# A change to a kernel

A Trainium2 kernel in raw Bass. Each change is traced through the code before it is run; then its result is given, and at the end why.

## The inputs

From the reference program:

~~~python
kernel_name = 'mk_dlrm_tower_d1_rec_r8_4e91fe'
~~~

The reference program's inputs, by name, type and shape:

~~~text
dense_ctx: float32 [512, 16]
ids: int32 [512, 39]
tbl_0: float32 [125000, 16]
tbl_1: float32 [1250, 16]
tbl_2: float32 [1000, 16]
tbl_3: float32 [1000, 16]
tbl_4: float32 [1250, 16]
tbl_5: float32 [12500, 16]
tbl_6: float32 [12500, 16]
tbl_7: float32 [1250, 16]
tbl_8: float32 [1000, 16]
tbl_9: float32 [1250, 16]
tbl_10: float32 [1000, 16]
tbl_11: float32 [1000, 16]
tbl_12: float32 [1000, 16]
tbl_13: float32 [12500, 16]
tbl_14: float32 [12500, 16]
tbl_15: float32 [1000, 16]
tbl_16: float32 [1000, 16]
tbl_17: float32 [1250, 16]
tbl_18: float32 [12500, 16]
tbl_19: float32 [125000, 16]
tbl_20: float32 [1250, 16]
tbl_21: float32 [1250, 16]
tbl_22: float32 [12500, 16]
tbl_23: float32 [12500, 16]
tbl_24: float32 [125000, 16]
tbl_25: float32 [1000, 16]
tbl_26: float32 [1000, 16]
tbl_27: float32 [1250, 16]
tbl_28: float32 [12500, 16]
tbl_29: float32 [125000, 16]
tbl_30: float32 [1250, 16]
tbl_31: float32 [1250, 16]
tbl_32: float32 [12500, 16]
tbl_33: float32 [125000, 16]
tbl_34: float32 [125000, 16]
tbl_35: float32 [12500, 16]
tbl_36: float32 [125000, 16]
tbl_37: float32 [125000, 16]
tbl_38: float32 [1000, 16]
W_top1: float32 [400, 512]
b_top1: float32 [512]
W_top2: float32 [512, 256]
b_top2: float32 [256]
W_top3: float32 [256, 1]
L0_rec_w0: float32 [1521, 128]
L0_rec_w1: float32 [4992, 128]
L0_rec_w2: float32 [4992, 128]
L0_rec_b0: float32 [128]
L0_rec_b1: float32 [128]
L0_rec_b2: float32 [128]
~~~

## The kernel

This version passes the check below.

~~~python
from contextlib import ExitStack
import concourse.bass as bass
from concourse import mybir
ALU = mybir.AluOpType
ACT = mybir.ActivationFunctionType
F32 = mybir.dt.float32
I32 = mybir.dt.int32
AX_X = mybir.AxisListType.X
P = 128
BATCH = 512
FIELDS = 39
EMB = 16
UNITS = 128
LAYERS = 3
TILE_B = 32
TILES = BATCH // TILE_B
N = TILE_B * EMB
H = N // 2
GROUP = P // TILE_B
GROUPS = -(-FIELDS // GROUP)
LAST_GROUP = FIELDS - GROUP * (GROUPS - 1)
SHIFTS = FIELDS // 2 + 1
PER_STEP = 3
STEPS0 = -(-SHIFTS // PER_STEP)
WIDE = FIELDS * PER_STEP
XT_ROWS = FIELDS + STEPS0 * PER_STEP - 1
LOADS0 = [(0, 2), (2, 4), (4, 6), (6, 7)]
PAIRS = 14
PAIR_GROUPS = -(-PAIRS // GROUP)
PLAIN_IN = [2, 0, 3, 0, 0, 0, 0, 3, 0, 0, 3]
def pair_fields(p):
    q, j = p // 2, 2 * (p % 2)
    return [(2 * GROUP * q + j + r, 2 * GROUP * q + GROUP + j + r) for r in range(2)]
def chunks():
    out, p = [], 0
    paired = [m for p in range(PAIRS // 2) for ab in pair_fields(p) for m in ab]
    plain = [m for m in range(FIELDS) if m not in paired]
    for n in PLAIN_IN:
        out.append(("D", plain[0], n) if n else ("P", p, 4))
        plain, p = plain[n:], p + (not n)
    return out
CHUNKS = chunks()
NCH = len(CHUNKS)
XB_ROW = [sum(n for _, _, n in CHUNKS[:c]) for c in range(NCH + 1)]
def chunk_of(row):
    return next(c for c in range(NCH) if XB_ROW[c + 1] > row)
PADS_AT = next(c for c in range(chunk_of(4), NCH) if CHUNKS[c][0] == "P")
FIRST_P = PLAIN_IN.index(0)
LAST_P = NCH - 1 - PLAIN_IN[::-1].index(0)
NP = PAIRS // 2
GATHERS_AFTER = {(1, LAST_P): (0, 7), (2, 6): (7, 8), (2, LAST_P): (8, 10)}
STEPS = 2 * NCH
PAIR_CHUNKS = [(k, c) for k in (1, 2) for c in range(NCH) if CHUNKS[c][0] == "P"]
T2_LATER = {(1, 5): 0, (1, 6): 1}
VECTOR_T2 = [kc for kc in PAIR_CHUNKS if kc in T2_LATER]
POOL_T2 = [kc for kc in PAIR_CHUNKS if kc not in T2_LATER]
RING = 14
RING_AT = [1, 3, 7, 10, 1, 5, 10, 0, 4, 8, 5, 1, 3, 7, 10, 0, 5, 9, 0, 3, 7, 11]
def ring_back(s):
    n = CHUNKS[s % NCH][2]
    for d in range(1, STEPS + 1):
        r = (s - d) % STEPS
        if RING_AT[r] < RING_AT[s] + n and RING_AT[s] < RING_AT[r] + CHUNKS[r % NCH][2]:
            return d
RING_BACK = [ring_back(s) for s in range(STEPS)]
SUM_SLOTS = 2
QUADS = [q for q in ((0, PAIRS // GROUP, GROUP), (PAIRS // GROUP, 1, PAIRS % GROUP)) if q[2]]
LEFT, RIGHT = slice(0, UNITS // 2), slice(UNITS // 2, UNITS)
N1, N2 = slice(0, H), slice(H, N)
PIECE = 3
TOP1, TOP2 = 512, 256
DENSE = 16
DENSE_AT = 32
Y_AT = 32
def build(nc, ids_in, base_in, masks_in, table, xt, xq, dense_t, w0a, w0b, w1, w2, b0, b1, b2,
          wt1, bt1, wt2, bt2, wt3, out):
    ctx = ExitStack()
    with ctx:
        def sb(name, shape, dt=F32):
            return ctx.enter_context(nc.sbuf_tensor(name, shape, dt))
        def pb(name):
            return ctx.enter_context(nc.psum_tensor(name, [P, N], F32))
        def sem(name):
            return ctx.enter_context(nc.semaphore(name))
        ids_sb = sb("ids_sb", [P, TILES * GROUPS], I32)
        base_sb = sb("base_sb", [P, GROUPS], I32)
        rows_of = sb("rows_of", [P, GROUPS], I32)
        masks = sb("masks", [P, 2])
        gathered = sb("gathered", [P, GROUPS, EMB])
        masked = sb("masked", [P, PAIR_GROUPS, EMB])
        mixed = sb("mixed", [P, PAIR_GROUPS, EMB])
        x3 = sb("x3", [WIDE, N])
        xr = sb("xr", [WIDE, STEPS0, N])
        xb = sb("xb", [P, FIELDS, N])
        z = sb("z", [P, RING, N])
        sums = sb("sums", [P, SUM_SLOTS, 3, 2, H])
        w0_sb = sb("w0_sb", [WIDE, STEPS0, UNITS])
        w_sb = [None, sb("w1_sb", [P, FIELDS, UNITS]), sb("w2_sb", [P, FIELDS, UNITS])]
        s_sb = [None, sb("s1_sb", [P, 3, PAIRS, UNITS // 2]), sb("s2_sb", [P, 3, PAIRS, UNITS // 2])]
        bias = sb("bias", [P, LAYERS])
        ones = sb("ones", [P, UNITS // 2])
        traw0 = sb("traw0", [P, N])
        raw12 = sb("raw12", [P, N])
        sq = sb("sq", [P, 2, N])
        v = sb("v", [P, N])
        cross = sb("cross", [P, N])
        ssum = sb("ssum", [P, LAYERS, TILE_B])
        inv = sb("inv", [P, LAYERS, TILE_B])
        rnorm = sb("rnorm", [P, LAYERS, TILE_B])
        feat = sb("feat", [P, TILES + LAYERS - 1, LAYERS, TILE_B])
        bt1_sb = sb("bt1_sb", [P, TOP1 // P])
        bt2_sb = sb("bt2_sb", [P, TOP2 // P])
        wt3_sb = sb("wt3_sb", [P, TOP2 // P])
        warm = sb("warm", [P, 1])
        w0m = z[0:WIDE, 0:2, :].rearrange("p a n -> p (a n)")[:, 0:STEPS0 * UNITS].rearrange(
            "p (k o) -> p k o", k=STEPS0)
        wt1_sb, wt1d_sb, dense_sb = xb[:, 0:3, :], xb[:, 3, 0:P], xb[:, 4, :]
        wt2_sb = xb[:, 5:7, :].rearrange("p a n -> p (a n)").rearrange("p (k o) -> p k o", o=TOP2)
        h1, h2 = z[:, 0:4, :], z[:, 4:6, :]
        y_sb = traw0[:, 0:P]
        acc0 = pb("acc0")
        acc = [None, pb("acc1"), pb("acc2")]
        mix_ps = pb("mix_ps")
        p7_ps = pb("p7_ps")
        t_ps = [pb("t0_ps"), pb("t1_ps")]
        nrm_ps = pb("nrm_ps")
        nrm, root, prod, half, dsum = (
            nrm_ps[:, r * LAYERS * TILE_B:(r + 1) * LAYERS * TILE_B].rearrange("p (k b) -> p k b", k=LAYERS)
            for r in range(5))
        dsum_alone = t_ps[1][:, 0:LAYERS * TILE_B].rearrange("p (k b) -> p k b", k=LAYERS)
        b11_ps = [None, acc0[:, :], t_ps[0][:, :]]
        h1_ps = [acc0, acc[1], mix_ps, p7_ps]
        ids_loaded, masks_loaded = sem("ids_loaded"), sem("masks_loaded")
        rows_ready, rows_seen = sem("rows_ready"), sem("rows_seen")
        rows_gathered, last_gathered = sem("rows_gathered"), sem("last_gathered")
        mixed_step, mixed_ready = sem("mixed_step"), sem("mixed_ready")
        xt_written, xq_written = sem("xt_written"), sem("xq_written")
        w0a_loaded, w0b_loaded = sem("w0a_loaded"), sem("w0b_loaded")
        w_loaded = [None, sem("w1_loaded"), sem("w2_loaded")]
        bias_loaded, small_loaded = sem("bias_loaded"), sem("small_loaded")
        w0_ready = sem("w0_ready")
        s_step = [None, sem("s1_step"), sem("s2_step")]
        ones_ready, pads_ready = sem("ones_ready"), sem("pads_ready")
        x3_loaded, x3_copied = sem("x3_loaded"), sem("x3_copied")
        xr_loaded = [sem(f"xr_loaded{g}") for g in range(len(LOADS0))]
        xb_loaded = [sem(f"xb_loaded{c}") for c in range(NCH)]
        z0_ready = sem("z0_ready")
        z_ready, z_used = sem("z_ready"), sem("z_used")
        b11_copied, vector_t2, pool_t2, t41_ready = sem("b11_copied"), sem("vector_t2"), sem("pool_t2"), sem("t41_ready")
        acc0_ready = sem("acc0_ready")
        cross_ready, p1_ready, u2_ready = sem("cross_ready"), sem("p1_ready"), sem("u2_ready")
        v_step, v_used = sem("v_step"), sem("v_used")
        scaled_ready = sem("scaled_ready")
        scaled1_ready, raw1_ready = sem("scaled1_ready"), sem("raw1_ready")
        t1_ready, t0_ready = sem("t1_ready"), sem("t0_ready")
        sq_ready = [sem(f"sq_ready{k}") for k in range(LAYERS)]
        raw_ready = [sem("raw_ready0"), None, sem("raw_ready2")]
        ssum_ready = [sem(f"ssum_ready{k}") for k in range(LAYERS)]
        dsum_ready = sem("dsum_ready")
        nrm_ready, root_ready = sem("nrm_ready"), sem("root_ready")
        norm_step = sem("norm_step")
        feat_ready = sem("feat_ready")
        h1_acc, h1_ready = sem("h1_acc"), sem("h1_ready")
        h2_acc, h2_ready = sem("h2_acc"), sem("h2_ready")
        y_acc, y_ready, y_written = sem("y_acc"), sem("y_ready"), sem("y_written")
        def at_first(i):
            return isinstance(i, int) and i == 0
        def chunks_to(i, k, c):
            return STEPS * i + (k - 1) * NCH + c + 1
        def mix_no(i, k):
            return 2 * i + k - 1
        def t2_count(i, k, c):
            mine = VECTOR_T2 if (k, c) in T2_LATER else POOL_T2
            return len(mine) * i + mine.index((k, c)) + 1
        def t41_count(i, k, c):
            return len(PAIR_CHUNKS) * i + PAIR_CHUNKS.index((k, c)) + 1
        def wait_slot(engine, i, k, c):
            n = PAIR_CHUNKS.index((k, c))
            kk, cc = PAIR_CHUNKS[n - SUM_SLOTS]
            if n >= SUM_SLOTS:
                engine.wait_ge(z_used, chunks_to(i, kk, cc))
            elif not at_first(i):
                engine.wait_ge(z_used, chunks_to(i - 1, kk, cc))
        def layers_of(first=False, last=False):
            return (1 if last else 0), (2 if first else 3)
        def load_x(engine, i):
            blk = xt[bass.ds(i, 1), :, :].rearrange("a m n -> (a m) n")
            src = bass.AP(blk.tensor, blk.offset, [[N, FIELDS], [0, PER_STEP], [1, N]])
            engine.dma_start(x3[:, :], src).then_inc(x3_loaded, 16)
        def load_shifted(engine, i, g):
            k0, k1 = LOADS0[g]
            blk = xt[bass.ds(i, 1), :, :].rearrange("a m n -> (a m) n")
            src = bass.AP(blk.tensor, blk.offset + k0 * N, [[N, FIELDS], [STEPS0 * N, PER_STEP], [1, (k1 - k0) * N]])
            engine.dma_start(xr[:, k0:k1, :].rearrange("p k n -> p (k n)"), src).then_inc(xr_loaded[g], 16)
        def write_rows(engine, i):
            def write(first, g0, g1, fields=GROUP):
                blk = xt[bass.ds(i, 1), first:first + (g1 - g0 - 1) * GROUP + fields, :].rearrange(
                    "a (g f) (b d) -> (a f b) g d", f=fields, d=EMB)
                engine.dma_start(blk, gathered[0:fields * TILE_B, g0:g1, :]).then_inc(xt_written, 16)
            engine.wait_ge(rows_gathered, 16 * (GROUPS - 1) * (i + 1))
            write(0, 0, GROUPS - 1)
            write(FIELDS, 0, (XT_ROWS - FIELDS) // GROUP)
            engine.wait_ge(last_gathered, 16 * (i + 1))
            write((GROUPS - 1) * GROUP, GROUPS - 1, GROUPS, LAST_GROUP)
        block = ctx.enter_context(nc.Block())
        @block.gpsimd
        def _(pool):
            nc.gpsimd.memset(ones[:, :], 1.0).then_inc(ones_ready, 1)
            pool.wait_ge(ids_loaded, 32)
            def gather(i, groups):
                if groups[0] == 0:
                    if not at_first(i):
                        pool.wait_ge(xt_written, 48 * i)
                        pool.wait_ge(mixed_ready, i)
                    nc.gpsimd.tensor_tensor(rows_of[:, :], ids_sb[:, bass.ts(i, GROUPS)], base_sb[:, :],
                                            ALU.add).then_inc(rows_ready, 1)
                    pool.wait_ge(rows_ready, i + 1)
                    pool.sem_inc(rows_seen, 1)
                for g in groups:
                    n = P if g < GROUPS - 1 else LAST_GROUP * TILE_B
                    nc.gpsimd.indirect_dma_start(
                        gathered[0:n, g, :], None, table[:, :],
                        bass.IndirectOffsetOnAxis(rows_of[0:n, g:g + 1], 0)
                        ).then_inc(rows_gathered if g < GROUPS - 1 else last_gathered, 16)
            def over_row(x):
                return x.rearrange("p (a b) -> p a b", a=1).broadcast_to([P, PAIR_GROUPS, EMB])
            def mix_rows(i):
                both = gathered[:, 0:2 * PAIR_GROUPS, :].rearrange("p (q s) d -> p q s d", s=2)
                pool.wait_ge(rows_gathered, 16 * (GROUPS - 1) * (i + 1))
                if at_first(i):
                    pool.wait_ge(masks_loaded, 16)
                else:
                    pool.wait_ge(xq_written, 16 * i)
                nc.gpsimd.tensor_tensor(masked[:, :, :], both[:, :, 1, :], over_row(masks[:, 1:2]),
                                        ALU.mult).then_inc(mixed_step, 1)
                nc.gpsimd.tensor_tensor(mixed[:, :, :], both[:, :, 0, :], over_row(masks[:, 0:1]),
                                        ALU.mult).then_inc(mixed_step, 1)
                pool.wait_ge(mixed_step, 2 * i + 2)
                nc.gpsimd.tensor_tensor(mixed[:, :, :], mixed[:, :, :], masked[:, :, :],
                                        ALU.add).then_inc(mixed_ready, 1)
            def pair_sums(i, k, c):
                p = CHUNKS[c][1]
                at = RING_AT[(k - 1) * NCH + c]
                n = (k - 1) * NP + p
                b11, t3 = z[:, at:at + 2, N1], z[:, at:at + 2, N2]
                b2 = z[:, at + 2:at + 4, :].rearrange("p r (h n) -> p h r n", h=2)
                t2, t41 = sums[:, n % SUM_SLOTS, 0, :, :], sums[:, n % SUM_SLOTS, 1:3, :, :]
                wait_slot(pool, i, k, c)
                if (k, c) in T2_LATER:
                    pool.wait_ge(vector_t2, t2_count(i, k, c))
                else:
                    pool.wait_ge(z_ready, chunks_to(i, k, c))
                    nc.gpsimd.tensor_tensor(t2, t3, b11, ALU.add).then_inc(pool_t2, 1)
                    pool.wait_ge(pool_t2, t2_count(i, k, c))
                t2_twice = t2.rearrange("p (a r) n -> p a r n", a=1).broadcast_to([P, 2, 2, H])
                nc.gpsimd.tensor_tensor(t41, b2, t2_twice, ALU.subtract).then_inc(t41_ready, 1)
            def tile(i, mix=True, gathers=True, last=False):
                for k in (1, 2):
                    for c in range(NCH):
                        if CHUNKS[c][0] == "D":
                            continue
                        pair_sums(i, k, c)
                        if k == 1 and c == FIRST_P and mix:
                            mix_rows(i + 1)
                        if gathers and (k, c) in GATHERS_AFTER:
                            gather(i + 2, range(*GATHERS_AFTER[k, c]))
                        if k == 2 and c == PADS_AT and last:
                            nc.gpsimd.memset(xb[:, 3:5, :], 0.0).then_inc(pads_ready, 1)
            gather(0, range(GROUPS))
            mix_rows(0)
            pool.wait_ge(xr_loaded[0], 16)
            gather(1, range(GROUPS))
            tile(0)
            with pool.Fori(1, TILES - 2) as i:
                tile(i)
            tile(TILES - 2, gathers=False)
            tile(TILES - 1, mix=False, gathers=False, last=True)
        @block.sync
        def _(sp):
            def load_weights(k, w):
                sp.dma_start(w_sb[k][:, :, :].rearrange("p (g f) o -> p g (f o)", f=PIECE),
                             w.rearrange("g p c -> p g c")).then_inc(w_loaded[k], 16)
            sp.dma_start(ids_sb[:, :], ids_in).then_inc(ids_loaded, 16)
            sp.dma_start(base_sb[:, :], base_in).then_inc(ids_loaded, 16)
            sp.dma_start(masks[:, :], masks_in).then_inc(masks_loaded, 16)
            sp.dma_start(w0m, w0b).then_inc(w0b_loaded, 16)
            sp.dma_start(w0_sb[:, :, :], w0a).then_inc(w0a_loaded, 16)
            load_weights(1, w1)
            load_weights(2, w2)
            def write_mixed(i):
                sp.wait_ge(mixed_ready, i + 1)
                blk = xq[bass.ds(i, 1), :, :].rearrange("a m n -> (a m) n")
                sp.dma_start(blk.rearrange("(q f) (b d) -> (f b) q d", f=GROUP, d=EMB),
                             mixed[:, :, :]).then_inc(xq_written, 16)
            def load_layer0(i):
                load_x(sp, i)
                for g in range(len(LOADS0)):
                    load_shifted(sp, i, g)
            def load_rows(c, blk, first, rows, at):
                src = blk[first:first + rows, :].rearrange("m n -> (m n)")
                sp.dma_start(xb[:, at:at + rows, :].rearrange("p m n -> p (m n)"),
                             bass.AP(src.tensor, src.offset, [[0, P], [1, rows * N]])).then_inc(xb_loaded[c], 16)
            def load_chunk(i, c):
                t, d, rows = CHUNKS[c]
                plain = xt[bass.ds(i, 1), :, :].rearrange("a m n -> (a m) n")
                mix = xq[bass.ds(i, 1), :, :].rearrange("a m n -> (a m) n")
                if t == "D":
                    load_rows(c, plain, d, rows, XB_ROW[c])
                else:
                    load_rows(c, mix, 2 * d, 2, XB_ROW[c])
                    load_rows(c, plain, pair_fields(d)[0][1], 2, XB_ROW[c] + 2)
            write_mixed(0)
            sp.wait_ge(xt_written, 48)
            for g in range(len(LOADS0)):
                load_shifted(sp, 0, g)
            sp.wait_ge(xq_written, 16)
            for g in range(len(LOADS0)):
                sp.wait_ge(xr_loaded[g], 16)
            for c in range(NCH):
                load_chunk(0, c)
                if c == NCH // 2:
                    write_rows(sp, 1)
            sp.wait_ge(xt_written, 96)
            sp.wait_ge(acc0_ready, 1)
            load_layer0(1)
            write_mixed(1)
            def load_fields(i):
                sp.wait_ge(xq_written, 16 * (i + 1))
                for c in range(NCH):
                    sp.wait_ge(z_ready, chunks_to(i - 1, 2, c))
                    load_chunk(i, c)
            with sp.Fori(1, TILES - 1) as i:
                load_fields(i)
                write_rows(sp, i + 1)
                write_mixed(i + 1)
                sp.wait_ge(xt_written, 48 * (i + 2))
                sp.wait_ge(acc0_ready, i + 1)
                load_layer0(i + 1)
            load_fields(TILES - 1)
            sp.wait_ge(z_ready, chunks_to(TILES - 1, 2, chunk_of(2)))
            sp.dma_start(wt1_sb, wt1[0:LAYERS * P, :].rearrange("(k p) o -> p k o", p=P)
                         ).then_inc(small_loaded, 16)
            sp.wait_ge(z_ready, chunks_to(TILES - 1, 2, chunk_of(6)))
            sp.dma_start(wt2_sb, wt2.rearrange("(k p) o -> p k o", p=P)).then_inc(small_loaded, 16)
            sp.wait_ge(pads_ready, 1)
            for j in range(TOP1 // P):
                r = slice(j * DENSE_AT, j * DENSE_AT + DENSE)
                sp.dma_start(wt1d_sb[r, :], wt1[LAYERS * P:LAYERS * P + DENSE, j * P:(j + 1) * P]
                             ).then_inc(small_loaded, 16)
                sp.dma_start(dense_sb[r, :], dense_t).then_inc(small_loaded, 16)
            sp.wait_ge(y_ready, 1)
            sp.dma_start(out.rearrange("(g n) a -> g (n a)", n=P),
                         traw0[0:P:Y_AT, 0:P]).then_inc(y_written, 16)
            sp.wait_ge(y_written, 16)
        @block.scalar
        def _(act):
            for k, b in enumerate((b0, b1, b2)):
                act.dma_start(bias[:, k:k + 1], b.rearrange("(p a) -> p a", a=1)).then_inc(bias_loaded, 16)
            act.wait_ge(ones_ready, 1)
            nc.scalar.activation(warm[:, :], ones[:, 0:1], ACT.Sqrt)
            act.wait_ge(bias_loaded, 48)
            write_rows(act, 0)
            act.wait_ge(xt_written, 48)
            load_x(act, 0)
            def evacuate0(i):
                act.wait_ge(acc0_ready, i + 1)
                if not at_first(i):
                    act.wait_ge(t0_ready, i)
                    act.wait_ge(feat_ready, i)
                if at_first(i):
                    nc.scalar.activation(t_ps[0][:, :], acc0[:, :], ACT.Identity, bias=bias[:, 0:1]).then_inc(t0_ready, 1)
                nc.scalar.activation(sq[:, 0, :], acc0[:, :], ACT.Square, bias=bias[:, 0:1]).then_inc(sq_ready[0], 1)
                nc.scalar.activation(traw0[:, :], acc0[:, :], ACT.Identity,
                                     bias=bias[:, 0:1]).then_inc(raw_ready[0], 1)
            def copy_x(i):
                act.wait_ge(x3_loaded, 16 * (i + 1))
                if isinstance(i, int) and i == 1:
                    act.wait_ge(feat_ready, 1)
                else:
                    act.wait_ge(z_ready, STEPS * (i - 1))
                nc.scalar.copy(t_ps[1][0:WIDE, :], x3[:, :]).then_inc(x3_copied, 1)
            def copy_b11(i, k):
                for c in range(NCH):
                    if (k, c) in T2_LATER:
                        act.wait_ge(z_ready, chunks_to(i, k, c))
                        if not at_first(i) or t2_count(0, k, c) > 1:
                            act.wait_ge(vector_t2, t2_count(i, k, c) - 1)
                        at = RING_AT[(k - 1) * NCH + c]
                        nc.scalar.copy(b11_ps[k].rearrange("p (r n) -> p r n", r=2), z[:, at:at + 2, N1]
                                       ).then_inc(b11_copied, 1)
            def carry(i, k):
                n = mix_no(i, k)
                act.wait_ge(z_used, chunks_to(i, k, LAST_P))
                if not (at_first(i) and k == 1):
                    act.wait_ge(v_step, 5 * n)
                    act.wait_ge(v_used, n)
                nc.scalar.copy(cross[RIGHT, N2], mix_ps[LEFT, N2]).then_inc(cross_ready, 1)
                nc.scalar.copy(p7_ps[RIGHT, N2], mix_ps[LEFT, N1]).then_inc(cross_ready, 1)
                act.wait_ge(v_step, 5 * n + 2)
                nc.scalar.copy(cross[LEFT, N1], cross[RIGHT, N2]).then_inc(u2_ready, 1)
                nc.scalar.copy(v[LEFT, N1], mix_ps[RIGHT, N1]).then_inc(p1_ready, 1)
            def evacuate1(i, last=False):
                if not last:
                    act.wait_ge(z0_ready, len(LOADS0) * (i + 2))
                if at_first(i):
                    act.wait_ge(scaled1_ready, 1)
                    nc.scalar.activation(t_ps[1][:, :], raw12[:, :], ACT.Identity, bias=bias[:, 1:2]).then_inc(t1_ready, 1)
                    nc.scalar.activation(sq[:, 1, :], raw12[:, :], ACT.Square, bias=bias[:, 1:2]).then_inc(sq_ready[1], 1)
                    nc.scalar.activation(raw12[:, :], raw12[:, :], ACT.Identity, bias=bias[:, 1:2]).then_inc(raw1_ready, 1)
                    return
                act.wait_ge(v_used, mix_no(i, 1) + 1)
                nc.scalar.copy(t_ps[1][:, :], raw12[:, :]).then_inc(t1_ready, 1)
                act.wait_ge(ssum_ready[2], i)
                nc.scalar.activation(sq[:, 1, :], raw12[:, :], ACT.Square).then_inc(sq_ready[1], 1)
            def evacuate2(i):
                act.wait_ge(scaled_ready, i + 1)
                act.wait_ge(ssum_ready[1], i + 1)
                nc.scalar.activation(sq[:, 1, :], raw12[:, :], ACT.Square, bias=bias[:, 2:3]).then_inc(sq_ready[2], 1)
                nc.scalar.activation(raw12[:, :], raw12[:, :], ACT.Identity,
                                     bias=bias[:, 2:3]).then_inc(raw_ready[2], 1)
            def square_root(event, k0, k1):
                act.wait_ge(nrm_ready, event + 1)
                nc.scalar.activation(root[:, k0:k1, :], nrm[:, k0:k1, :], ACT.Sqrt).then_inc(root_ready, 1)
            def tile(i, first=False, last=False):
                if not first:
                    carry(i - 1, 2)
                    evacuate2(i - 1)
                copy_b11(i, 1)
                if not last:
                    copy_x(i + 1)
                carry(i, 1)
                evacuate1(i, last)
                if not last:
                    evacuate0(i + 1)
                copy_b11(i, 2)
                square_root(i + 1, *layers_of(first, last))
            evacuate0(0)
            square_root(0, 0, 1)
            tile(0, first=True)
            with act.Fori(1, TILES - 1) as i:
                tile(i)
            act.dma_start(bt1_sb[:, :], bt1.rearrange("(k p) -> p k", p=P),
                          allow_slow_non_contiguous=True).then_inc(small_loaded, 16)
            act.dma_start(bt2_sb[:, :], bt2.rearrange("(k p) -> p k", p=P),
                          allow_slow_non_contiguous=True).then_inc(small_loaded, 16)
            act.dma_start(wt3_sb[:, :], wt3.rearrange("(k p) a -> p (k a)", p=P),
                          allow_slow_non_contiguous=True).then_inc(small_loaded, 16)
            tile(TILES - 1, last=True)
            carry(TILES - 1, 2)
            evacuate2(TILES - 1)
            square_root(TILES + 1, 2, 3)
            act.wait_ge(small_loaded, 13 * 16)
            for j in range(TOP1 // P):
                act.wait_ge(h1_acc, j + 1)
                nc.scalar.activation(h1[:, j, :], h1_ps[j][:, :], ACT.Relu,
                                     bias=bt1_sb[:, j:j + 1]).then_inc(h1_ready, 1)
            for j in range(TOP2 // P):
                act.wait_ge(h2_acc, j + 1)
                nc.scalar.activation(h2[:, j, :], t_ps[j][:, :], ACT.Relu,
                                     bias=bt2_sb[:, j:j + 1]).then_inc(h2_ready, 1)
            act.wait_ge(y_acc, 1)
            nc.scalar.copy(y_sb, nrm_ps[:, 0:P]).then_inc(y_ready, 1)
        @block.vector
        def _(dve):
            def over_d(x):
                return x.rearrange("p (b a) -> p b a", a=1).broadcast_to([P, TILE_B, EMB])
            def by_sample(x):
                return x.rearrange("p (b d) -> p b d", d=EMB)
            def mixed_weights(k, part):
                for q, groups, count in QUADS:
                    rows = w_sb[k][:, 2 * GROUP * q:2 * GROUP * (q + groups), :].rearrange(
                        "p (q s j) o -> p q s j o", s=2, j=GROUP)
                    a11, a21 = rows[:, :, 0, 0:count, LEFT], rows[:, :, 0, 0:count, RIGHT]
                    a12, a22 = rows[:, :, 1, 0:count, LEFT], rows[:, :, 1, 0:count, RIGHT]
                    mine = slice(GROUP * q, GROUP * q + groups * count)
                    s1, s2, s4 = (s_sb[k][:, r, mine, :].rearrange("p (q j) o -> p q j o", j=count) for r in range(3))
                    if part:
                        dve.wait_ge(s_step[k], part * len(QUADS))
                    else:
                        dve.wait_ge(w_loaded[k], 16)
                    out_, x, y, op = [(s1, a21, a22, ALU.add), (s2, s1, a11, ALU.subtract),
                                      (s4, a12, s2, ALU.subtract), (a21, a11, a21, ALU.subtract)][part]
                    nc.vector.tensor_tensor(out_, x, y, op).then_inc(s_step[k], 1)
            def products0(i, groups):
                if at_first(i):
                    dve.wait_ge(x3_loaded, 16)
                    x = x3[:, :]
                else:
                    dve.wait_ge(x3_copied, i)
                    x = t_ps[1][0:WIDE, :]
                for g in groups:
                    k0, k1 = LOADS0[g]
                    dve.wait_ge(xr_loaded[g], 16 * (i + 1))
                    nc.vector.tensor_tensor(
                        xr[:, k0:k1, :],
                        x.rearrange("p (a n) -> p a n", a=1).broadcast_to([WIDE, k1 - k0, N]),
                        xr[:, k0:k1, :], ALU.mult).then_inc(z0_ready, 1)
            def products(i, k, c):
                s = (k - 1) * NCH + c
                (kind, _, n), at = CHUNKS[c], RING_AT[s]
                if c == 0:
                    dve.wait_ge(t0_ready if k == 1 else t1_ready, i + 1)
                if k == 1:
                    dve.wait_ge(xb_loaded[c], (16 if kind == "D" else 32) * (i + 1))
                back = RING_BACK[s]
                if back <= s:
                    dve.wait_ge(z_used, STEPS * i + s - back + 1)
                elif not at_first(i):
                    dve.wait_ge(z_used, STEPS * (i - 1) + s - back + 1 + STEPS)
                nc.vector.tensor_tensor(
                    z[:, at:at + n, :],
                    t_ps[k - 1][:, :].rearrange("p (a n) -> p a n", a=1).broadcast_to([P, n, N]),
                    xb[:, XB_ROW[c]:XB_ROW[c] + n, :], ALU.mult).then_inc(z_ready, 1)
            def later_t2(i, k, c):
                for kk, cc in VECTOR_T2:
                    if kk == k and cc + T2_LATER[kk, cc] == c:
                        at = RING_AT[(k - 1) * NCH + cc]
                        slot = PAIR_CHUNKS.index((k, cc)) % SUM_SLOTS
                        wait_slot(dve, i, k, cc)
                        dve.wait_ge(b11_copied, t2_count(i, k, cc))
                        nc.vector.tensor_tensor(sums[:, slot, 0, :, :], z[:, at:at + 2, N2],
                                                b11_ps[k].rearrange("p (r n) -> p r n", r=2),
                                                ALU.add).then_inc(vector_t2, 1)
            def shared_sums(i, k):
                n = mix_no(i, k)
                dve.wait_ge(cross_ready, 2 * n + 1)
                nc.vector.tensor_tensor(cross[RIGHT, N2], cross[RIGHT, N2], mix_ps[RIGHT, N1],
                                        ALU.add).then_inc(v_step, 1)
                dve.wait_ge(v_step, 5 * n + 1)
                nc.vector.tensor_tensor(cross[RIGHT, N2], cross[RIGHT, N2], mix_ps[RIGHT, N2],
                                        ALU.add).then_inc(v_step, 1)
                dve.wait_ge(v_step, 5 * n + 2)
                dve.wait_ge(cross_ready, 2 * n + 2)
                nc.vector.tensor_tensor(v[RIGHT, N1], cross[RIGHT, N2], p7_ps[RIGHT, N1], ALU.add).then_inc(v_step, 1)
                dve.wait_ge(v_step, 5 * n + 3)
                nc.vector.tensor_tensor(v[RIGHT, N2], v[RIGHT, N1], p7_ps[RIGHT, N2], ALU.add).then_inc(v_step, 1)
                dve.wait_ge(u2_ready, n + 1)
                nc.vector.tensor_tensor(v[LEFT, N2], cross[LEFT, N1], mix_ps[LEFT, N1], ALU.add).then_inc(v_step, 1)
            def add_shared(i, k):
                n = mix_no(i, k)
                dve.wait_ge(z_used, chunks_to(i, k, NCH - 1))
                dve.wait_ge(v_step, 5 * n + 5)
                dve.wait_ge(p1_ready, n + 1)
                if k == 1 and at_first(i):
                    nc.vector.tensor_tensor(acc[1][:, :], acc[1][:, :], v[:, :], ALU.add).then_inc(v_used, 1)
                    dve.wait_ge(v_used, n + 1)
                    nc.vector.tensor_tensor(by_sample(raw12[:, :]), by_sample(acc[1][:, :]),
                                            over_d(rnorm[:, 0, :]), ALU.mult).then_inc(scaled1_ready, 1)
                elif k == 1:
                    nc.vector.scalar_tensor_tensor(raw12[:, :], acc[1][:, :], bias[:, 1:2], v[:, :],
                                                   ALU.add, ALU.add).then_inc(v_used, 1)
                else:
                    nc.vector.tensor_tensor(acc[2][:, :], acc[2][:, :], v[:, :], ALU.add).then_inc(v_used, 1)
                    dve.wait_ge(v_used, n + 1)
                    nc.vector.tensor_tensor(by_sample(raw12[:, :]), by_sample(acc[2][:, :]),
                                            over_d(rnorm[:, 1, :]), ALU.mult).then_inc(scaled_ready, 1)
            def sum_squares(k, i):
                dve.wait_ge(sq_ready[k], i + 1)
                nc.vector.tensor_reduce(ssum[:, k, :], by_sample(sq[:, min(k, 1), :]),
                                        axis=AX_X, op=ALU.add).then_inc(ssum_ready[k], 1)
            def sum_d(k, i, into=dsum):
                if k != 1:
                    dve.wait_ge(raw_ready[k], i + 1)
                elif at_first(i):
                    dve.wait_ge(raw1_ready, 1)
                nc.vector.tensor_reduce(into[:, k, :], by_sample((traw0 if k == 0 else raw12)[:, :]),
                                        axis=AX_X, op=ALU.add).then_inc(dsum_ready, 1)
            def norm_sums(k, i):
                sum_d(k, i)
                sum_squares(k, i)
            def normalize(event, k0, k1):
                dve.wait_ge(root_ready, event + 1)
                nc.vector.reciprocal(inv[:, k0:k1, :], root[:, k0:k1, :]).then_inc(norm_step, 1)
                dve.wait_ge(norm_step, 4 * event + 1)
                nc.vector.tensor_tensor(prod[:, k0:k1, :], nrm[:, k0:k1, :], inv[:, k0:k1, :],
                                        ALU.mult).then_inc(norm_step, 1)
                dve.wait_ge(norm_step, 4 * event + 2)
                nc.vector.scalar_tensor_tensor(half[:, k0:k1, :], prod[:, k0:k1, :], -0.5, inv[:, k0:k1, :],
                                               ALU.mult, ALU.mult).then_inc(norm_step, 1)
                dve.wait_ge(norm_step, 4 * event + 3)
                nc.vector.scalar_tensor_tensor(rnorm[:, k0:k1, :], half[:, k0:k1, :], 1.5, inv[:, k0:k1, :],
                                               ALU.add, ALU.mult).then_inc(norm_step, 1)
            def features(event, k0, k1, dsum=dsum):
                if k0 == 0:
                    dve.wait_ge(dsum_ready, 1 if at_first(event) else 3 * event)
                else:
                    dve.wait_ge(dsum_ready, LAYERS * TILES - (2 - k0))
                dve.wait_ge(norm_step, 4 * event + 4)
                cols = feat[:, bass.ds(event, 1), :, :].rearrange("p a k b -> p (a k) b")
                nc.vector.tensor_tensor(cols[:, k0:k1, :], dsum[:, k0:k1, :], rnorm[:, k0:k1, :],
                                        ALU.mult).then_inc(feat_ready, 1)
            def scale0(i):
                nc.vector.scalar_tensor_tensor(by_sample(t_ps[0][:, :]), by_sample(acc0[:, :]), bias[:, 0:1],
                                               over_d(rnorm[:, 0, :]), ALU.add, ALU.mult).then_inc(t0_ready, 1)
            def tile(i, first=False, last=False):
                for c in range(NCH):
                    products(i, 1, c)
                    later_t2(i, 1, c)
                    if c == 1 and first:
                        sum_squares(0, 0)
                        sum_d(0, 0, dsum_alone)
                    if c == 2 and first:
                        normalize(0, 0, 1)
                        features(0, 0, 1, dsum_alone)
                    if c == 1 and not first:
                        shared_sums(i - 1, 2)
                    if c == 3 and not first:
                        add_shared(i - 1, 2)
                    if c == 7 and not first:
                        norm_sums(2, i - 1)
                    if c == 9 and not last:
                        products0(i + 1, (0, 1, 2,))
                    if c == 10 and not last:
                        products0(i + 1, (3,))
                shared_sums(i, 1)
                add_shared(i, 1)
                for c in range(NCH):
                    products(i, 2, c)
                    later_t2(i, 2, c)
                    if c == 3:
                        norm_sums(1, i)
                    if c == 5 and not last:
                        norm_sums(0, i + 1)
                    if c == 8:
                        normalize(i + 1, *layers_of(first, last))
                    if c == 9:
                        features(i + 1, *layers_of(first, last))
                        if not last:
                            scale0(i + 1)
            dve.wait_ge(w0a_loaded, 16)
            dve.wait_ge(w0b_loaded, 16)
            nc.vector.tensor_tensor(w0_sb[:, :, :], w0_sb[:, :, :], w0m, ALU.add).then_inc(w0_ready, 1)
            for part in range(4):
                mixed_weights(1, part)
            for part in range(2):
                mixed_weights(2, part)
            products0(0, range(len(LOADS0)))
            for part in range(2, 4):
                mixed_weights(2, part)
            tile(0, first=True)
            with dve.Fori(1, TILES - 1) as i:
                tile(i)
            tile(TILES - 1, last=True)
            shared_sums(TILES - 1, 2)
            add_shared(TILES - 1, 2)
            sum_squares(2, TILES - 1)
            sum_d(2, TILES - 1, dsum_alone)
            normalize(TILES + 1, 2, 3)
            features(TILES + 1, 2, 3, dsum_alone)
        @block.tensor
        def _(pe):
            def layer0(i):
                if not at_first(i):
                    pe.wait_ge(raw_ready[0], i)
                    pe.wait_ge(t0_ready, i)
                for g, (k0, k1) in enumerate(LOADS0):
                    pe.wait_ge(z0_ready, len(LOADS0) * i + g + 1)
                    for k in range(k0, k1):
                        for o in (LEFT, RIGHT):
                            last = nc.tensor.matmul(acc0[o, :], w0_sb[:, k, o], xr[:, k, :],
                                                    start=(k == 0), stop=(k == STEPS0 - 1))
                last.then_inc(acc0_ready, 1)
            def direct(i, k, c):
                _, field, n = CHUNKS[c]
                at = RING_AT[(k - 1) * NCH + c]
                for r in range(n):
                    for o in (LEFT, RIGHT):
                        last = nc.tensor.matmul(acc[k][o, :], w_sb[k][:, field + r, o], z[:, at + r, :],
                                                start=(c == 0 and r == 0), stop=(c == NCH - 1 and r == n - 1),
                                                skip_group_check=True)
                last.then_inc(z_used, 1)
            def pairs(i, k, c):
                p = CHUNKS[c][1]
                at = RING_AT[(k - 1) * NCH + c]
                n = (k - 1) * NP + p
                slot = n % SUM_SLOTS
                first, final = c == FIRST_P, c == LAST_P
                def block(bank, side, cols, weights, moving, start=False, stop=False):
                    return nc.tensor.matmul(bank[side, cols], weights, moving, start=start, stop=stop,
                                            skip_group_check=True)
                for r, (a, b) in enumerate(pair_fields(p)):
                    s4 = s_sb[k][:, 2, 2 * p + r, :]
                    block(acc[k], LEFT, N1, w_sb[k][:, b, LEFT], z[:, at + 2 + r, N1])
                    block(mix_ps, RIGHT, N1, w_sb[k][:, a, LEFT], z[:, at + r, N1], first and r == 0, final and r == 1)
                    block(acc[k], LEFT, N2, s4, z[:, at + 2 + r, N2])
                    block(p7_ps, RIGHT, N1, w_sb[k][:, a, RIGHT], z[:, at + r, N2], first and r == 0, final and r == 1)
                pe.wait_ge(vector_t2 if (k, c) in T2_LATER else pool_t2, t2_count(i, k, c))
                block(mix_ps, LEFT, N2, s_sb[k][:, 1, 2 * p, :], sums[:, slot, 0, 0, :], first, final)
                block(mix_ps, RIGHT, N2, s_sb[k][:, 1, 2 * p + 1, :], sums[:, slot, 0, 1, :], False, final)
                pe.wait_ge(t41_ready, t41_count(i, k, c))
                for r, (a, b) in enumerate(pair_fields(p)):
                    block(mix_ps, LEFT, N1, s_sb[k][:, 0, 2 * p + r, :], sums[:, slot, 2, r, :], False, final and r == 1)
                    last = block(acc[k], RIGHT, N1, w_sb[k][:, b, RIGHT], sums[:, slot, 1, r, :])
                last.then_inc(z_used, 1)
            def layer(i, k, chunks, first=False):
                for c in chunks:
                    if c == 0 and not at_first(i):
                        if k == 1:
                            pe.wait_ge(v_used, mix_no(i - 1, 1) + 1)
                        else:
                            pe.wait_ge(scaled_ready, i)
                    if first and c == 0:
                        pe.wait_ge(s_step[k], 4 * len(QUADS))
                    if c == FIRST_P and not (at_first(i) and k == 1):
                        pe.wait_ge(v_step, 5 * mix_no(i, k))
                        pe.wait_ge(p1_ready, mix_no(i, k))
                    pe.wait_ge(z_ready, chunks_to(i, k, c))
                    if CHUNKS[c][0] == "D":
                        direct(i, k, c)
                    else:
                        pairs(i, k, c)
            def add_partitions(event, k0, k1):
                for k in range(k0, k1):
                    pe.wait_ge(ssum_ready[k], event - k + 1)
                if not at_first(event):
                    pe.wait_ge(feat_ready, event)
                for o in (LEFT, RIGHT):
                    last = nc.tensor.matmul(nrm_ps[o, k0 * TILE_B:k1 * TILE_B], ones[:, :],
                                            ssum[:, k0:k1, :].rearrange("p k b -> p (k b)"),
                                            start=True, stop=True)
                last.then_inc(nrm_ready, 1)
            def tile(i, first=False, last=False):
                if first:
                    layer(i, 1, range(2), first)
                    add_partitions(0, 0, 1)
                    layer(i, 1, range(2, NCH))
                else:
                    layer(i, 1, range(NCH))
                if not last:
                    layer0(i + 1)
                layer(i, 2, range(0, 6), first)
                add_partitions(i + 1, *layers_of(first, last))
                layer(i, 2, range(6, NCH), first)
            pe.wait_ge(w0_ready, 1)
            pe.wait_ge(ones_ready, 1)
            layer0(0)
            tile(0, first=True)
            with pe.Fori(1, TILES - 1) as i:
                tile(i)
            tile(TILES - 1, last=True)
            pe.wait_ge(small_loaded, 13 * 16)
            pe.wait_ge(feat_ready, TILES + 1)
            pe.wait_ge(raw_ready[0], TILES)
            pe.wait_ge(v_used, mix_no(TILES - 1, 1) + 1)
            for j in range(TOP1 // P):
                o = slice(j * P, (j + 1) * P)
                if j == 2:
                    pe.wait_ge(v_step, 5 * mix_no(TILES, 1))
                    pe.wait_ge(p1_ready, mix_no(TILES, 1))
                    add_partitions(TILES + 1, 2, 3)
                for k in range(LAYERS - 1):
                    nc.tensor.matmul(h1_ps[j][:, :], wt1_sb[:, k, o], feat[:, k:k + TILES, k, :],
                                     start=(k == 0), stop=False)
            for j in range(TOP1 // P):
                r = slice(j * DENSE_AT, (j + 1) * DENSE_AT)
                nc.tensor.matmul(h1_ps[j][:, :], wt1d_sb[r, :], dense_sb[r, :], start=False, stop=False)
            pe.wait_ge(feat_ready, TILES + 2)
            for j in range(TOP1 // P):
                o = slice(j * P, (j + 1) * P)
                nc.tensor.matmul(h1_ps[j][:, :], wt1_sb[:, LAYERS - 1, o], feat[:, LAYERS - 1:LAYERS - 1 + TILES, LAYERS - 1, :],
                                 start=False, stop=True).then_inc(h1_acc, 1)
            for k in range(TOP1 // P):
                pe.wait_ge(h1_ready, k + 1)
                for j in range(TOP2 // P):
                    last = nc.tensor.matmul(t_ps[j][:, :], wt2_sb[:, k, j * P:(j + 1) * P], h1[:, k, :],
                                            start=(k == 0), stop=(k == TOP1 // P - 1))
                    if k == TOP1 // P - 1:
                        last.then_inc(h2_acc, 1)
            for k in range(TOP2 // P):
                pe.wait_ge(h2_ready, k + 1)
                for g in range(BATCH // P):
                    last = nc.tensor.matmul(nrm_ps[g * Y_AT:g * Y_AT + 1, 0:P], wt3_sb[:, k:k + 1],
                                            h2[:, k, g * P:(g + 1) * P],
                                            start=(k == 0), stop=(k == TOP2 // P - 1))
            last.then_inc(y_acc, 1)
def kernel(**inputs):
    import numpy as np
    import concourse.bacc as bacc
    from concourse import mybir as mb
    from concourse.bass_utils import run_bass_kernel_spmd as run
    a = {name: np.ascontiguousarray(v) for name, v in inputs.items()}
    tables = [a[f"tbl_{f}"] for f in range(FIELDS)]
    vocab = [t.shape[0] for t in tables]
    starts = np.concatenate([[0], np.cumsum(vocab)])[:FIELDS]
    ids = np.zeros((BATCH, GROUPS * GROUP), np.int32)
    ids[:, :FIELDS] = a["ids"]
    ids = ids.reshape(TILES, TILE_B, GROUPS, GROUP).transpose(3, 1, 0, 2).reshape(P, TILES * GROUPS)
    base = np.zeros(GROUPS * GROUP, np.int32)
    base[:FIELDS] = starts
    base = np.repeat(base.reshape(GROUPS, GROUP).T, TILE_B, axis=0)
    w0 = a["L0_rec_w0"].reshape(FIELDS, FIELDS, UNITS)
    w0a, w0b = (np.zeros((WIDE, STEPS0, UNITS), np.float32) for _ in range(2))
    h = np.arange(FIELDS)
    for k in range(STEPS0):
        for j in range(PER_STEP):
            s = k + STEPS0 * j
            if s < SHIFTS:
                w0a[j::PER_STEP, k] = w0[h, (h + s) % FIELDS]
            if 0 < s < SHIFTS:
                w0b[j::PER_STEP, k] = w0[(h + s) % FIELDS, h]
    def by_unit(w):
        w = w.reshape(FIELDS // PIECE, PIECE, UNITS, UNITS).transpose(0, 2, 1, 3)
        return np.ascontiguousarray(w.reshape(FIELDS // PIECE, UNITS, PIECE * UNITS))
    second = (np.arange(P) % TILE_B >= TILE_B // 2).astype(np.float32)
    masks = np.stack([1.0 - 2.0 * second, second], axis=1).astype(np.float32)
    ins = {
        "ids": np.ascontiguousarray(ids), "base": np.ascontiguousarray(base), "masks": np.ascontiguousarray(masks), "table": np.concatenate(tables),
        "dense_t": np.ascontiguousarray(a["dense_ctx"].T), "w0a": w0a, "w0b": w0b,
        "w1": by_unit(a["L0_rec_w1"]), "w2": by_unit(a["L0_rec_w2"]), "b0": a["L0_rec_b0"], "b1": a["L0_rec_b1"],
        "b2": a["L0_rec_b2"], "wt1": a["W_top1"], "bt1": a["b_top1"], "wt2": a["W_top2"], "bt2": a["b_top2"],
        "wt3": a["W_top3"],
    }
    nc = bacc.Bacc("TRN2", target_bir_lowering=False, num_devices=1, dynamic_dma_scratch_size=4096)
    t = {n: nc.dram_tensor(f"in_{n}", v.shape, mb.dt.from_np(v.dtype), kind="ExternalInput").ap()
         for n, v in ins.items()}
    xt = nc.dram_tensor("xt", [TILES, XT_ROWS, N], mb.dt.float32, kind="Internal").ap()
    xq = nc.dram_tensor("xq", [TILES, GROUP * PAIR_GROUPS, N], mb.dt.float32, kind="Internal").ap()
    out = nc.dram_tensor("out_y", [BATCH, 1], mb.dt.float32, kind="ExternalOutput").ap()
    build(nc, t["ids"], t["base"], t["masks"], t["table"], xt, xq, t["dense_t"], t["w0a"], t["w0b"], t["w1"], t["w2"],
          t["b0"], t["b1"], t["b2"], t["wt1"], t["bt1"], t["wt2"], t["bt2"], t["wt3"], out)
    r = run(nc, [{f"in_{n}": v for n, v in ins.items()}], core_ids=[0])
    return r.results[0]["out_y"]
~~~

## The check

Each version is built for the chip and then run in the instruction-level simulator with its race detector on. The run must end, and the outputs must be finite and agree with the reference within bounds. A version can fail by a data race, a semaphore race, a deadlock, NaN or inf, wrong values, a read of memory that it has not written, or a refusal by the build. The simulator fills memory that was never written with NaN and refuses most reads of bytes that still belong to an earlier tile. The race detector takes semaphore waits and drains, with what follows from them, as order. Queue order serves between TensorE's matmuls and transposes, except in the row-tile case below; on another engine it does not order a compute instruction's write after an earlier compute instruction's read, whatever the distance. It also counts as data races, when nothing orders them, two engines on one PSUM bank and 32-partition quadrant, reads included; two matmuls from different row tiles of one tiling mode into one bank and quadrant; and two Pool instructions in which different Q7 cores both read or both write the same 16 partitions, the cores being counted from each operand's start partition. A wait on an engine's compute instruction covers its earlier compute instructions. Most reads of SBUF or PSUM bytes last written under another tensor's name are refused, padding included.

## Change 1, to the kernel above

~~~diff
--- before.py
+++ after.py
@@ -51,7 +51,7 @@
 GATHERS_AFTER = {(1, LAST_P): (0, 7), (2, 6): (7, 8), (2, LAST_P): (8, 10)}
 STEPS = 2 * NCH
 PAIR_CHUNKS = [(k, c) for k in (1, 2) for c in range(NCH) if CHUNKS[c][0] == "P"]
-T2_LATER = {(1, 5): 0, (1, 6): 1}
+T2_LATER = {(1, 5): 0, (1, 6): 1, (2, 6): 0}
 VECTOR_T2 = [kc for kc in PAIR_CHUNKS if kc in T2_LATER]
 POOL_T2 = [kc for kc in PAIR_CHUNKS if kc not in T2_LATER]
 RING = 14
@@ -596,10 +596,10 @@
                 for c in range(NCH):
                     products(i, 1, c)
                     later_t2(i, 1, c)
-                    if c == 1 and first:
+                    if c == 6 and first:
                         sum_squares(0, 0)
                         sum_d(0, 0, dsum_alone)
-                    if c == 2 and first:
+                    if c == 8 and first:
                         normalize(0, 0, 1)
                         features(0, 0, 1, dsum_alone)
                     if c == 1 and not first:
@@ -721,9 +721,9 @@
                 last.then_inc(nrm_ready, 1)
             def tile(i, first=False, last=False):
                 if first:
-                    layer(i, 1, range(2), first)
+                    layer(i, 1, range(8), first)
                     add_partitions(0, 0, 1)
-                    layer(i, 1, range(2, NCH))
+                    layer(i, 1, range(8, NCH))
                 else:
                     layer(i, 1, range(NCH))
                 if not last:
~~~

### Trace

1. The hunks in order.
 - Hunk 1: `T2_LATER` gains `(2, 6): 0`. It touches `VECTOR_T2`, `POOL_T2`, the counts of `vector_t2`, `pool_t2` and `b11_copied`, `sums` slots, and the bank `t_ps[0]` through `b11_ps[2]`.
 - Hunk 2: in DVE `tile(0)`, `sum_squares(0, 0)` and `sum_d(0, 0, dsum_alone)` go from c=1 to c=6, and `normalize(0,0,1)`/`features` from c=2 to c=8. It touches `ssum`, `t_ps[1]`, `nrm_ps`, `feat`.
 - Hunk 3: PE `add_partitions(0, 0, 1)` goes from after chunks 0–1 to after chunks 0–7 of layer 1, touching `nrm_ready`.

2. Constants. `PLAIN_IN` gives NCH = 11, with pair chunks at c = 1, 3, 4, 5, 6, 8, 9. `PAIR_CHUNKS` has 14 entries, and (2,6) is index 11, slot 1. `VECTOR_T2` becomes [(1,5), (1,6), (2,6)] and `POOL_T2` falls to 11 entries. DVE meets the three in that order (c=5, c=7 of layer 1, c=6 of layer 2), so counts 3i+1, 3i+2, 3i+3 agree with issue order.

3. Does the new copy into `t_ps[0]` clash with readers or writers of that bank? Act waits `z_ready` ≥ chunks_to(i,2,6) = 22i+18, which covers all layer 1 products, the readers of `t_ps[0]`. Layer 2 products read `t_ps[1]`. The sum reads the bank after `b11_copied` ≥ 3i+3. The later writer is `scale0` at c=9. It follows DVE's own waits on `norm_step` from c=8, and a wait on an engine's compute instruction covers its earlier compute instructions. So no bank clash there.

4. Are the `sums` slots safe? For (2,6), `wait_slot` names index 9, (2,4), so DVE waits `z_used` ≥ 22i+16 before writing slot 1. Pool then waits `vector_t2` ≥ 3i+3 before t41, and PE picks `vector_t2` by the same test. The next user of slot 1, (2,9), waits for z_used of (2,6). Operands are z rows 9–10, half-width 256, against a 2×256 view of one bank: legal for ScalarE and VectorE, with one PSUM input.

5. Can hunk 1 stall in a middle tile, i = 5? Act reaches `copy_b11(5, 2)` after `evacuate0(6)`, whose needs are `acc0_ready` ≥ 7, `t0_ready` ≥ 6, `feat_ready` ≥ 6. PE runs `layer0(6)` before layer 2, and the other two come from tile 4. DVE's c=5 `norm_sums(0, 6)` already needs that evacuation. In the last tile `evacuate0` is absent and Act arrives sooner. Progress holds.

6. Now hunks 2 and 3 at tile 0. Who feeds whom before c=6? Act's program reads `evacuate0(0)`, then `square_root(0, 0, 1)`, then `tile(0, first=True)`. The root does `act.wait_ge(nrm_ready, event + 1)`, here ≥ 1. Only `add_partitions(0, 0, 1)` can make the first increment, and it waits `ssum_ready[0]` ≥ 1.

7. DVE in tile 0 runs products for c = 0 to 5. At c=5 `later_t2` finds (1,5): 0 and executes `dve.wait_ge(b11_copied, t2_count(i, k, cc))`, i.e. ≥ 1. `sum_squares(0, 0)`, which raises `ssum_ready[0]`, now stands at c=6, behind that wait.

8. Who raises `b11_copied` first? `copy_b11(0, 1)`, the first call in Act's `tile(0)`, thus behind `square_root(0, 0, 1)`. Could Act pass the root by another increment? `nrm_ready` has one producer, and every other call lies later on PE. The cycle is closed: Act waits for `nrm_ready`, PE needs `ssum_ready[0]`, DVE needs `b11_copied`, Act owes it.

9. PE closes a second loop. `layer(0, 1, range(8))` contains chunk 5, whose `pairs` waits `vector_t2` ≥ 1, the result of the very DVE instruction held in step 7. So `add_partitions` cannot be reached even if `ssum` were ready. In the earlier order, sums at c=1 and partitions after chunk 1 let the root finish before chunk 5.

10. Could something fail sooner? DVE's products 0–4 depend on `t0_ready`, set by Act before the root, and on `z_used` of earlier chunks. Pool handles (1,1), (1,3), (1,4) on `pool_t2` alone. Those accesses keep their waits. The moved work on `t_ps[1]` never runs.

11. Weighing: hunk 1 holds up on its own. Hunks 2 and 3 place the first normalization behind a sum that needs Act, while Act is parked on that normalization. This is met in tile 0 on every schedule, so a hang is expected before any output.

Verdict before the run: it deadlocks (chance of passing: 2 in 100).

### Result

The version deadlocked.

~~~text
DeadlockException: Deadlock detected!
simulate(): machine quiescent with 44 timeline(s) still parked — deadlock:
  core 0 I-1138: parked on SemWait { wait: SyncWait { sync_type: semaphore, id: 141, ant_name: Some("b11_copied"), wait_mode: sem_ge_imm, wait_value: Some(1), wait_reg: None }, receive_overhead_ns: 7 }
  core 0 I-150: parked on SemWait { wait: SyncWait { sync_type: semaphore, id: 142, ant_name: Some("vector_t2"), wait_mode: sem_ge_imm, wait_value: Some(1), wait_reg: None }, receive_overhead_ns: 35 }
  core 0 I-1751: parked on SemWait { wait: SyncWait { sync_type: semaphore, id: 142, ant_name: Some("vector_t2"), wait_mode: sem_ge_imm, wait_value: Some(1), wait_reg: None }, receive_overhead_ns: 29 }
[cut]
~~~

## Trying a fix

Steps 6 to 9 hold: I-1138 is the wait for `b11_copied` 1, and I-150 and I-1751 wait for `vector_t2` 1. The message is cut. Moving the first root behind `copy_b11(0, 1)` opens both loops and keeps every moved line.

~~~diff
--- before.py
+++ after.py
@@ -426,5 +426,9 @@
                     carry(i - 1, 2)
                     evacuate2(i - 1)
+                if first:
+                    act.wait_ge(raw_ready[0], 1)
                 copy_b11(i, 1)
+                if first:
+                    square_root(0, 0, 1)
                 if not last:
                     copy_x(i + 1)
@@ -436,5 +440,4 @@
                 square_root(i + 1, *layers_of(first, last))
             evacuate0(0)
-            square_root(0, 0, 1)
             tile(0, first=True)
             with act.Fori(1, TILES - 1) as i:
~~~

The copies free `vector_t2` 1 and 2, so PE passes chunk 7 and raises `nrm_ready` before DVE's wait at c=8. `copy_x(1)` still follows the root. The new risk is `acc0`: the copy now precedes DVE's waits on `evacuate0(0)`, so the wait on `raw_ready[0]` must order its write after those reads. That covers all three activations. The counts of hunk 1 agree, so a pass is likely. Chance of passing: 88 in 100.

The patched version passed the check.

The printed lines of the failing run do not include Act's wait for `nrm_ready`; it is read from the code. The run confirms that the cycle is gone; the patched version was not run on a chip. The patch cures the fault and keeps the change whole, but gives up a root before the `copy_b11(0, 1)` copies. "DVE's waits on `evacuate0(0)`" is too wide: the `t0_ready` wait at c=0 still comes first. The sums at c=3, `normalize` at c=4 and `range(5)` on PE would be another place by the code, which no run tried. No run tested hunk 1 alone.

## Why change 1 failed

The deciding rule is the code's waits and queue order: a wait that parks an engine also holds back everything behind it on that engine. The kernel before change 1 has the same Act order, protected by the sums at c=1 and the partitions after chunk 1. A chip would hang too: the Trainium skill's page on debugging hangs lists unsatisfiable semaphore waits.

The trace in hindsight. The verdict was right, and steps 6 to 9 decided it. Step 10 is false where Pool handles (1,1), (1,3), (1,4) "on `pool_t2` alone": each also waits for `z_ready` (2, 4, 5), and (1,4), index 2, waits for `z_used` ≥ 2 through `wait_slot`. Those waits are satisfiable, so the finding stands. The trace did not test the order between the `traw0` read of `acc0` and the `copy_b11` write, which the sums at c=1 had carried through `z_ready` ≥ 6. The failing run hung before any (2,6) chunk, but the patched version keeps `(2, 6): 0` and passed, which agrees with steps 2 to 5 on hunk 1.

To carry over. When work is moved later in one engine's queue, list each wait now in front of it and follow its producer, through other engines too, to see whether it is parked on the moved work's result; also check which reads the old position had ordered.
